# A change to a kernel

A Trainium2 kernel in raw Bass. Each change is traced through the code before it is run; then its result is given, and at the end why.

## The inputs

From the reference program:

~~~python
kernel_name = 'mk_perceiver_d2_seqx_r4_52f1ef'
~~~

The reference program's inputs, by name, type and shape:

~~~text
x: float32 [8, 64, 256]
ctx_1024: float32 [8, 1024, 256]
mask_BxSxS2_bk0: bool [8, 64, 1024]
L0_xattn_Wq: float32 [256, 256]
L0_xattn_Wkv: float32 [512, 256]
L0_xattn_Wo: float32 [256, 256]
L0_xattn_nbias: float32 [1]
L0_attn_W_B: float32 [256, 256]
L0_attn_b_B: float32 [256]
L0_attn_W_C: float32 [256, 256]
L0_attn_b_C: float32 [256]
L0_attn_W_dt1: float32 [256, 64]
L0_attn_b_dt1: float32 [64]
L0_attn_W_dt2: float32 [64, 256]
L0_attn_b_dt2: float32 [256]
L0_attn_omega_base: float32 [256]
L0_attn_D: float32 [256]
L0_attn_W_out: float32 [256, 256]
L0_attn_b_out: float32 [256]
L0_ffn_q_w: float32 [256, 256]
L0_ffn_q_b: float32 [256]
L0_ffn_k_w: float32 [256, 128]
L0_ffn_k_b: float32 [128]
L0_ffn_v_w: float32 [256, 128]
L0_ffn_v_b: float32 [128]
L0_ffn_o_w: float32 [256, 256]
L0_ffn_o_b: float32 [256]
L0_ffn_router_w: float32 [256, 8]
L0_ffn_router_b: float32 [8]
L0_ffn_w1: float32 [8, 256, 512]
L0_ffn_b1: float32 [8, 512]
L0_ffn_w2: float32 [8, 512, 256]
L0_ffn_b2: float32 [8, 256]
L1_xattn_w_q: float32 [256, 1024]
L1_xattn_w_k: float32 [256, 1024]
L1_xattn_w_v: float32 [256, 1024]
L1_xattn_w_o: float32 [1024, 256]
L1_attn_Wq: float32 [256, 512]
L1_attn_bq: float32 [512]
L1_attn_Wk: float32 [256, 512]
L1_attn_bk: float32 [512]
L1_attn_Wv: float32 [256, 512]
L1_attn_bv: float32 [512]
L1_attn_Wo: float32 [512, 256]
L1_attn_bo: float32 [256]
L1_attn_alpha: float32 [8, 64]
L1_attn_aug_param: float32 [1, 8, 64]
L1_attn_ln_scale: float32 [256]
L1_attn_ln_bias: float32 [256]
L1_ffn_Wg: float32 [256, 8]
L1_ffn_bg: float32 [8]
L1_ffn_W1: float32 [8, 256, 1024]
L1_ffn_b1: float32 [8, 1024]
L1_ffn_W2: float32 [8, 1024, 256]
L1_ffn_b2: float32 [8, 256]
~~~

## The kernel

This version passes the check below. Parts that the changes do not touch are left out, as marked.

~~~python
import concourse.bass as bass
from concourse import mybir
from contextlib import ExitStack
F32 = mybir.dt.float32
F32R = mybir.dt.float32r
BF16 = mybir.dt.bfloat16
U8 = mybir.dt.uint8
ALU = mybir.AluOpType
ACT = mybir.ActivationFunctionType
AX = mybir.AxisListType.X
P = 128
B, T, D = 8, 64, 256
NT = B * T
TT = NT // P
DC = D // P
S = 1024
# ... lines 17 to 35 left out
    def step(ins, wait=True):
# ... lines 37 to 41 left out
class Core:
    def __init__(self, nc, ctx):
        self.nc, self.ctx, self.sems = nc, ctx, []
        self.x = self.sb("resid", [P, TT, D])
        self.xn = self.sb("xn", [P, TT, D])
        self.xnT = self.sb("xnT", [P, DC, NT])
        self.ident = self.sb("ident", [P, P])
# ... lines 49 to 51 left out
        self.std = self.sb("std", [P, TT])
        self.rstd = self.sb("rstd", [P, TT])
        self.newton = self.sb("newton", [P, TT])
        self.psum = ctx.enter_context(nc.psum_tensor("ps", [P, 4096], F32))
        self.ps = [self.psum[:, 1024 * i:1024 * i + 1024] for i in range(4)]
# ... lines 57 to 65 left out
    def warm(self, bank, count):
        for _ in range(count):
            self.nc.tensor.matmul(self.bank(bank)[:, 0:P], self.ident[:], self.ident[:], start=True, stop=True)
    def bank(self, i):
        return self.ps[i // 2][:, 512 * (i % 2):512 * (i % 2) + 512]
class Norm:
    def __init__(self, core, tag):
        self.c = core
        self.var = core.sem(tag + "_ln_var")
        self.std = core.sem(tag + "_ln_std")
        self.xn = core.sem(tag + "_xn_ready")
        self.xnT_psum = core.sem(tag + "_xnT_psum")
        self.xnT = core.sem(tag + "_xnT_ready")
    def vector_stats(self, step, src, first=0):
        c, nc = self.c, self.c.nc
        for j in range(first, TT):
            step(nc.vector.bn_stats(c.stats[:, j, :], src[:, j, :]), j == TT - 1)
        for j in range(TT):
            step(nc.vector.bn_aggr(c.meanvar[:, j, :], c.stats[:, j, :]), j == TT - 1)
    def vector_norm(self, eng, step, src, dst, eps, ready, first=0):
        c, nc = self.c, self.c.nc
        self.vector_stats(step, src, first)
        nc.vector.tensor_scalar(c.vareps[:], c.meanvar[:, :, 1], eps, None, ALU.add).then_inc(self.var, 1)
        self.vector_rstd(eng, step)
        for j in range(TT):
            nc.vector.tensor_scalar(dst[:, j, :], src[:, j, :], c.meanvar[:, j, 0:1], c.rstd[:, j:j + 1],
                                    ALU.subtract, ALU.mult).then_inc(ready, 1)
    def vector_rstd(self, eng, step):
        c, nc = self.c, self.c.nc
        eng.wait_ge(self.std, 1)
        step(nc.vector.reciprocal(c.rstd[:], c.std[:]))
        step(nc.vector.tensor_tensor(c.newton[:], c.rstd[:], c.rstd[:], ALU.mult))
        step(nc.vector.scalar_tensor_tensor(c.newton[:], c.newton[:], -0.5, c.vareps[:], ALU.mult, ALU.mult))
        step(nc.vector.scalar_tensor_tensor(c.rstd[:], c.newton[:], 1.5, c.rstd[:], ALU.add, ALU.mult))
    def vector(self, eng, step, first=0):
        c, nc = self.c, self.c.nc
        self.vector_norm(eng, step, c.x, c.xn, LN_EPS, self.xn, first)
        self.vector_transposed(eng)
# ... lines 104 to 109 stand in the diff
        eng.wait_ge(self.var, 1)
        nc.scalar.activation(c.std[:], c.vareps[:], ACT.Sqrt).then_inc(self.std, 1)
    def scalar(self, eng):
        c, nc = self.c, self.c.nc
        self.scalar_std(eng)
# ... lines 115 to 128 stand in the diff
            eng.wait_ge(self.xn, j + 1)
            for k in range(DC):
                last = nc.tensor.transpose(c.bank(k)[:, j * P:(j + 1) * P], c.xn[:, j, k * P:(k + 1) * P],
                                           c.ident[:])
            last.then_inc(self.xnT_psum, 1)
def product3(nc, out, a, b, start, stop, skip=False):
    for n, (i, j) in enumerate(((0, 0), (0, 1), (1, 0))):
        last = nc.tensor.matmul(out, a[i], b[j], start=start and n == 0, stop=stop and n == 2,
                                skip_group_check=skip)
    return last
def xattn0(core, x_d, ctxT_d, maskT_d, wqT_d, wkvT_d, woT_d, nbias_d):
    nc = core.nc
    H, HD = 16, 16
    HC = P // HD
    RT, HR = 4, 2
    NU, NP = 4, 4
    PIECES = 8
    LAST = B * KT
    BIG = 1e30
    with ExitStack() as ctx:
        sb = lambda name, shape, dt=F32: core.sb("a_" + name, shape, dt, ctx)
        sem = lambda name: core.sem("a_" + name)
        wq = sb("wq", [P, DC, D])
        wkv = sb("wkv", [P, DC, 2 * D])
        wkv_hi, wkv_lo = sb("wkv_hi", [P, DC, 2 * D], F32R), sb("wkv_lo", [P, DC, 2 * D], F32R)
        wo = sb("wo", [P, 4, D])
        nb = sb("nb", [P, 1])
        ctxT = sb("ctxT", [P, DC, S])
        ctx_hi = [sb(f"ctx_hi{i}", [P, DC, S], F32R) for i in range(2)]
        ctx_lo = [sb(f"ctx_lo{i}", [P, DC, S], F32R) for i in range(2)]
        kT = [sb(f"kT{i}", [P, DC, S]) for i in range(2)]
        v = [sb(f"v{i}", [P, KT, H, 2 * HD]) for i in range(2)]
        spread = sb("spread", [P, 4, 32])
        qT = sb("qT", [P, DC, NT])
# ... lines 163 to 187 left out
        norm = Norm(core, "a")
        ident, x = core.ident, core.x
# ... lines 190 to 222 left out
        def _(pool):
            g = nc.gpsimd
            step = stepper(pool, pool_step)
            step(g.memset(ident[:], 0.0))
            g.affine_select(out=ident[:], in_=ident[:], compare_op=ALU.not_equal, fill=1.0, base=0,
# ... lines 228 to 242 left out
        def _(act):
            A = nc.scalar
            def split_first(h, c):
                half = slice(512 * h, 512 * h + 512)
                act.wait_ge(ctx_in[h], 16)
                A.copy(ctx_hi[0][:, c, half], ctxT[:, c, half]).then_inc(hi_ready, 1)
            def split(b, c):
# ... lines 250 to 252 left out
                A.copy(ctx_hi[b % 2][:, c, :], ctxT[:, c, :]).then_inc(hi_ready, 1)
# ... lines 254 to 259 left out
            def evict(m):
                b, n = m // PIECES, m % PIECES
                act.wait_ge(kv_psum, m + 1)
                bank = core.bank(4 + n % 2)
                if n < 4:
                    c, h = n % 2, n // 2
                    if b >= 2:
                        act.wait_ge(s_psum, KT * (b - 1))
                    A.copy(kT[b % 2][:, c, 512 * h:512 * h + 512], bank).then_inc(kv_ready, 1)
                else:
                    if b >= 2:
                        act.wait_ge(pv, KT * (b - 1))
                    A.copy(v[b % 2][:, 2 * (n - 4):2 * (n - 4) + 2, :, 0:HD],
                           bank.rearrange("p (k h d) -> p k h d", k=2, h=H)).then_inc(kv_ready, 1)
            def numerators(b):
                act.wait_ge(pv, KT * (b + 1))
                if b >= 1:
                    act.wait_ge(o_ready, b)
                A.copy(num[:], core.bank(6 + b % 2)[:, 0:256].rearrange("p (h t) -> p h t", t=T)
                       ).then_inc(num_ready, 1)
            def squares(n):
                act.wait_ge(u_ready, n + 1)
                if n >= NP:
                    act.wait_ge(pv, n - NP + 1)
                A.activation(pr[:, n % NP, :], u[:, n % NU, :], ACT.Square, bias=nb[:],
                             scale=HD ** -0.5).then_inc(p_ready, 1)
            act.wait_ge(ident_ready, 1)
            A.activation(dummy[:], ident[:, 0:1], ACT.Sqrt)
            act.wait_ge(wk_in, 16)
            A.copy(wkv_hi[:, :, 0:D], wkv[:, :, 0:D]).then_inc(w_hi, 1)
            for h in range(2):
                for c in range(DC):
                    split_first(h, c)
            act.wait_ge(wv_in, 16)
            A.copy(wkv_hi[:, :, D:2 * D], wkv[:, :, D:2 * D]).then_inc(w_hi, 1)
            evict(0)
            evict(1)
# ... lines 297 to 303 stand in the diff
            evict(7)
            for c in range(DC):
                act.wait_ge(q_psum, c + 1)
                A.copy(qT[:, c, :], core.bank(2 + c)).then_inc(q_ready, 1)
            act.wait_ge(const, 1)
            act.wait_ge(q_ready, DC)
            queries(0)
            evict(PIECES)
            act.wait_ge(w_in, 32)
            squares(0)
            evict(PIECES + 1)
            squares(1)
            evict(PIECES + 2)
            split(2, 0)
            for b in range(B):
                for j in range(KT // 2):
                    if j == 0 and b > 0:
                        numerators(b - 1)
                    for i in range(2):
                        n = KT * b + 2 * j + 2 + i
                        if n < LAST:
                            squares(n)
                    for m in ahead(b, j):
                        evict(m)
                    if j == 0 and b + 2 < B:
                        split(b + 2, 1)
                    if j == 3 and b + 3 < B:
                        split(b + 3, 0)
                    if j == 1 and b + 1 < B:
                        queries(b + 1)
            numerators(B - 1)
        @block.vector
        def _(dve):
            V = nc.vector
# ... lines 338 to 352 left out
            def limits(b):
                dve.wait_ge(mask_in, 16 * b + 16)
                V.tensor_scalar(big[:], mask_u8[:], -BIG, BIG, ALU.mult, ALU.add).then_inc(mask_read, 1)
                dve.wait_ge(mask_read, b + 1)
                V.tensor_scalar(cap[b % 2][:], bc(big[:], 2, DC * HR), floor[:], None, ALU.add).then_inc(cap_ready, 1)
            def clamp(n):
                b, k = n // KT, n % KT
                dve.wait_ge(s_psum, 2 * (n // 2) + 2)
                if k == 0:
                    dve.wait_ge(cap_ready, b + 1)
                if n >= NU:
                    dve.wait_ge(p_ready, n - NU + 1)
                side = slice(256 * (n % 2), 256 * (n % 2) + 256)
                V.scalar_tensor_tensor(u[:, n % NU, :].rearrange("p (r w) -> p r w", r=RT),
                                       core.psum[:, 0:2048].rearrange("p (r w) -> p r w", r=RT)[:, :, side], floor[:],
                                       bc(cap[b % 2][:, k, :, :].rearrange("p h t -> p (h t)"), 1, RT), ALU.max,
                                       ALU.min).then_inc(u_ready, 1)
            def normalize(b, parts=1):
                dve.wait_ge(den_psum, b + 1)
                step(V.tensor_scalar(den[:], core.bank(6 + b % 2)[:, 256:512].rearrange("p (h t) -> p h t", t=T), 1e-32,
                                     None, ALU.add))
                for i in range(parts):
                    heads = slice(4 // parts * i, 4 // parts * i + 4 // parts)
                    step(V.reciprocal(den[:, heads, :], den[:, heads, :]))
                    V.tensor_tensor(oT[:, heads, b, :], num[:, heads, :], den[:, heads, :], ALU.mult
                                    ).then_inc(o_ready, 1)
            def residual(j):
                dve.wait_ge(y_psum, j + 1)
                V.tensor_tensor(x[:, 2 * j:2 * j + 2, :], x[:, 2 * j:2 * j + 2, :],
                                core.bank(4 + j).rearrange("p (j d) -> p j d", d=D), ALU.add).then_inc(x_out, 1)
            remainder_weights(0)
            for h in range(2):
                for c in range(DC):
                    remainder_first(h, c)
# ... lines 387 to 393 stand in the diff
            step(V.tensor_scalar(floor[:], nb[:], -float(HD ** 0.5), None, ALU.mult))
            limits(0)
            clamp(0)
            clamp(1)
            for b in range(B):
                for j in range(KT // 2):
                    for i in range(2):
                        n = KT * b + 2 * j + 2 + i
                        if n < LAST:
                            clamp(n)
                    if j < DC and b + 2 < B:
                        remainder(b + 2, j)
                    if j == 2 and b + 1 < B:
                        limits(b + 1)
                    if j == 3 and b > 0:
                        normalize(b - 1)
            residual(0)
            dve.wait_ge(x_out, 1)
            for j in range(2):
                V.bn_stats(core.stats[:, j, :], x[:, j, :])
            normalize(B - 1, 2)
            residual(1)
        @block.tensor
        def _(pe):
            t = nc.tensor
            w2 = (wkv_hi, wkv_lo)
            def piece(m):
                b, n = m // PIECES, m % PIECES
                c2 = (ctx_hi[b % 2], ctx_lo[b % 2])
                bank = core.bank(4 + n % 2)
                if b == 0 and n in (0, 2):
                    pe.wait_ge(lo_ready, DC * (n // 2) + DC)
                elif b > 0 and n == 0:
                    pe.wait_ge(lo_ready, split_count(b, DC - 1))
# ... lines 428 to 499 left out
            pe.wait_ge(norm.xnT, DC)
            pe.wait_ge(w_in, 32)
            for c in range(DC):
                for k in range(DC):
                    last = t.matmul(core.bank(2 + c), wq[:, k, c * P:(c + 1) * P], core.xnT[:, k, :],
# ... lines 505 to 542 left out
def memory0(core, a):
# ... lines 544 to 548 left out
    with ExitStack() as ctx:
# ... lines 550 to 556 left out
        t1 = sb("t1", [RANK + 1, NT])
# ... lines 558 to 565 left out
        retT = sb("retT", [P, DC, NT])
# ... lines 567 to 578 left out
        norm = Norm(core, "b")
        x, xn, xnT = core.x, core.xn, core.xnT
# ... lines 581 to 596 left out
        def _(pool):
# ... lines 598 to 613 left out
            pool.wait_ge(norm.xn, TT)
            step(g.tensor_tensor(base[:], xn[:], bc(skip[:], 1, TT), ALU.mult))
            g.tensor_tensor(base[:], base[:], x[:], ALU.add).then_inc(base_ready, 1)
        @block.scalar
        def _(act):
            A = nc.scalar
            norm.scalar(act)
            A.activation(dummy[:], core.ident[:, 0:1], ACT.Exp)
# ... lines 622 to 625 left out
            for h in range(HALVES):
# ... lines 627 to 629 left out
                A.activation(part(ez, h), part(ez, h), ACT.Exp, scale=-1.0).then_inc(ez_ready, 1)
# ... lines 631 to 640 left out
            for h in range(HALVES):
                act.wait_ge(retT_psum, h + 1)
                A.copy(retT[:, :, 2 * P * h:2 * P * h + 2 * P],
                       core.bank(h).rearrange("p (c n) -> p c n", c=DC)).then_inc(retT_ready, 1)
        @block.vector
        def _(dve):
# ... lines 647 to 680 left out
            for h in range(HALVES):
                dve.wait_ge(b_psum, h + 1)
                step(V.tensor_tensor(part(content, h), sums(4, h), part(xn, h), ALU.mult), h == 1)
# ... lines 684 to 700 left out
        def _(pe):
# ... lines 702 to 718 left out
            for c in range(DC):
                last = t.matmul(core.bank(2)[0:RANK, :], wdt1[:, c, :], xnT[:, c, :], start=c == 0, stop=c == DC - 1)
# ... lines 721 to 732 left out
            for j in range(TT):
                last = project(4, xnT, wB, j)
# ... lines 735 to 741 left out
            for j in range(TT):
                last = project(6, xnT, wC, j)
# ... lines 744 to 752 left out
            def transposes(h):
                pe.wait_ge(ret_ready, h + 1)
                for c in range(DC):
                    for j in range(2):
                        last = t.transpose(core.bank(h)[:, P * (2 * c + j):P * (2 * c + j) + P],
                                           mr[:, 2 * h + j, c * P:(c + 1) * P], core.ident[:])
# ... lines 759 to 773 left out
class Gate:
    def __init__(self, core, ctx, tag, top, scale):
# ... lines 776 to 783 left out
        self.wT = sb("_gate_wT", [E, NT])
# ... lines 785 to 818 left out
        last = V.scalar_tensor_tensor(w[:], self.rank[:], float(self.top), p[:], ALU.is_lt, ALU.mult)
# ... lines 820 to 828 left out
    def scalar(self, act):
        A = self.c.nc.scalar
        act.wait_ge(self.shifted, 1)
        A.activation(self.p[:], self.p[:], ACT.Exp).then_inc(self.exp, 1)
# ... lines 833 to 840 left out
class Experts:
    LAG, RH, RG = 2, 4, 4
    def __init__(self, core, ctx, tag, gate, hidden, func, in_ready, in_count):
# ... lines 844 to 854 left out
        self.inp = [sb(f"_in_{n}", [P, DC, NT], F32R) for n in ("hi", "lo")]
        self.h = sb("_h", [P, self.RH, NT])
        self.hp = [sb(f"_h_{n}", [P, self.RG, NT], F32R) for n in ("hi", "lo")]
# ... lines 858 to 907 left out
            body(e)
    def wait_slot(self, engine, sem, e, f, ring):
        wait_if_positive(engine, sem, self.NF * e + f + 1 - ring)
    def high(self, act, e, i):
        raw, (hi, _) = self.parts()[i]
        NF, HF = self.NF, self.HF
        act.wait_ge(self.inn[i], 16 * e + 16)
        if not isinstance(e, int) or e > 0:
            act.wait_ge(self.h_psum if i < 2 else self.y, NF * e - (NF - HF if i % 2 == 0 else 0))
        self.c.nc.scalar.copy(hi[:], raw[:]).then_inc(self.hi[i], 1)
    def scalar_first(self, act):
        for i in (0, 2, 1, 3):
            self.high(act, 0, i)
    def scalar(self, act, inT):
        A, NF = self.c.nc.scalar, self.NF
        def body(e):
            for f in range(NF):
                n = NF * e + f
                act.wait_ge(self.h_psum, n + 1)
                self.wait_slot(act, self.h_lo, e, f, self.RH)
                bias = self.b1[:, e, f:f + 1] if isinstance(e, int) else self.b1[:, bass.ds(e, 1), f]
                A.activation(self.h[:, f % self.RH, :], self.c.bank(f % 4), self.func,
                             bias=bias).then_inc(self.h_ready, 1)
                act.wait_ge(self.h_ready, n + 1)
                self.wait_slot(act, self.y, e, f, self.RG)
                A.copy(self.hp[0][:, f % self.RG, :], self.h[:, f % self.RH, :]).then_inc(self.h_hi, 1)
                if f < 2 and (not isinstance(e, int) or e > 0):
                    self.high(act, e, (1, 3)[f])
                if f >= NF - 2 and (not isinstance(e, int) or e < E - 1):
                    self.high(act, e + 1, (0, 2)[f - NF + 2])
        act.wait_ge(self.in_ready, self.in_count)
        A.copy(self.inp[0][:], inT[:]).then_inc(self.in_hi, 1)
        self.gate.scalar(act)
        act.wait_ge(self.b_in, 32)
# ... lines 942 to 947 stand in the diff
            dve.wait_ge(self.h_hi, self.NF * e + f + 1)
            V.tensor_tensor(self.hp[1][:, f % self.RG, :], self.h[:, f % self.RH, :],
                            self.hp[0][:, f % self.RG, :].bitcast(F32), ALU.subtract).then_inc(self.h_lo, 1)
        def accumulate(e):
            dve.wait_ge(self.y, self.NF * e + self.NF)
            wait_if_positive(dve, self.y_read, TT * e)
            for j in range(TT):
                weight = self.gate.w[:, j, e:e + 1] if isinstance(e, int) else self.gate.w[:, j, bass.ds(e, 1)]
                V.scalar_tensor_tensor(x[:, j, :], self.c.bank(4 + j)[:, 0:D], weight, x[:, j, :], ALU.mult,
                                       ALU.add).then_inc(self.y_read, 1)
        def body(e):
            for f in range(self.NF):
                if f == 1 and (not isinstance(e, int) or e > 0):
                    accumulate(e - 1)
                low(e, f)
        dve.wait_ge(self.in_hi, 1)
        V.tensor_tensor(self.inp[1][:], inT[:], self.inp[0][:].bitcast(F32), ALU.subtract).then_inc(self.in_lo, 1)
        self.gate.vector(dve, step)
        each(dve, E, body)
        dve.wait_ge(self.y_read, TT * (E - 1))
        for i in range(2):
            dve.wait_ge(self.bias_psum, i + 1)
            V.tensor_tensor(x[:, 2 * i:2 * i + 2, :], x[:, 2 * i:2 * i + 2, :],
                            self.c.bank(1 + i).rearrange("p (j d) -> p j d", d=D), ALU.add
                            ).then_inc(self.bias_read, 1)
        dve.wait_ge(self.bias_read, 2)
        for j in range(TT + 1):
            if j < TT:
                dve.wait_ge(self.y_tile, j + 1)
                V.scalar_tensor_tensor(x[:, j, :], self.c.bank(4 + j)[:, 0:D], self.gate.w[:, j, E - 1:E], x[:, j, :],
                                       ALU.mult, ALU.add).then_inc(self.x_done, 1)
            if j >= 1:
                dve.wait_ge(self.x_done, j)
                V.bn_stats(self.c.stats[:, j - 1, :], x[:, j - 1, :]).then_inc(self.x_stats, 1)
        dve.wait_ge(self.x_stats, TT)
    def tensor(self, pe):
# ... lines 984 to 1021 left out
        for j in range(TT):
            last = t.transpose(self.c.bank(0)[0:E, j * P:(j + 1) * P], self.gate.w[:, j, :], self.c.ident[:])
# ... lines 1024 to 1074 left out
def ffn0(core, a):
# ... lines 1076 to 1082 left out
    with ExitStack() as ctx:
        sem = lambda name: core.sem("c_" + name)
        mlaT = core.sb("c_mlaT", [P, DC, NT], F32, ctx)
# ... lines 1086 to 1088 left out
        norm = Norm(core, "c")
        x, xn, xnT = core.x, core.xn, core.xnT
        with ExitStack() as inner:
# ... lines 1092 to 1096 left out
            qT, kT = sb("qT", [P, NT]), sb("kT", [P, NT])
# ... lines 1098 to 1102 left out
            ao, aoT = sb("ao", [P, TT, H, HD]), sb("aoT", [P, NT])
# ... lines 1104 to 1126 left out
            def _(pool):
# ... lines 1128 to 1142 left out
                pool.wait_ge(norm.xn, TT)
                g.tensor_tensor(x[:], x[:], xn[:], ALU.add).then_inc(x_hs, 1)
                mixture.prepare_gpsimd(pool)
            @block.scalar
            def _(act):
                A = nc.scalar
                norm.scalar_std(act)
                A.activation(dummy[:], core.ident[:, 0:1], ACT.Exp)
# ... lines 1151 to 1157 left out
                def exponentials(j):
                    act.wait_ge(s_shifted, j + 1)
                    A.activation(pr[:, j, :, :], pr[:, j, :, :], ACT.Exp, scale=HD ** -0.5
                                 ).then_inc(p_ready, 1)
                def turned(j):
                    for half in range(2):
# ... lines 1164 to 1166 left out
                        A.copy(pT[:, j % 2, 512 * half:512 * half + 512], core.bank(4 + half)).then_inc(pT_ready, 1)
# ... lines 1168 to 1171 left out
                def projected(half):
                    cols = slice(NT // 2 * half, NT // 2 * half + NT // 2)
# ... lines 1174 to 1178 left out
                def values(b):
                    act.wait_ge(v_psum, b + 1)
                    for g in range(2):
                        half = slice(T * g, T * g + T)
                        A.copy(vd[half, 4 * b:4 * b + 4, :, g, 0:HD], vp(b)[half, :, :, g, :]).then_inc(vd_ready, 1)
# ... lines 1184 to 1228 left out
            def _(pe):
                t = nc.tensor
                def project(bank, w):
                    for c in range(DC):
                        last = t.matmul(core.bank(bank), w[:, c, :], xnT[:, c, :], start=c == 0, stop=c == DC - 1)
                    return last
                def values(b):
                    for g in range(2):
                        for c in range(DC):
                            last = t.matmul(core.ps[2][T * g:T * g + T, b * P:(b + 1) * P],
                                            xnT[:, c, b * T:b * T + T], wv[:, c, :], start=c == 0,
# ... lines 1240 to 1254 left out
                def transposes(j):
                    pe.wait_ge(p_ready, j + 1)
                    for half in range(2):
# ... lines 1258 to 1261 left out
                        for h in range(4 * half, 4 * half + 4):
                            last = t.transpose(core.ps[2][:, h * P:(h + 1) * P],
                                               pr[:, j, 2 * h:2 * h + 2, :].rearrange("p h t -> p (h t)"),
                                               core.ident[:])
# ... lines 1266 to 1279 left out
                def turn(j):
# ... lines 1281 to 1283 left out
                    t.transpose(core.bank(7)[:, j * P:(j + 1) * P], ao[:, j, :, :].rearrange("p h d -> p (h d)"),
                                core.ident[:]).then_inc(oT_psum, 1)
                def output(half):
                    pe.wait_ge(s_shifted, TT - 1)
                    pe.wait_ge(oT_ready, 2 * half + 2)
                    cols = slice(NT // 2 * half, NT // 2 * half + NT // 2)
# ... lines 1290 to 1321 left out
def xattn1(core, a, finished, early):
# ... lines 1323 to 1326 left out
    x, xn, xnT = core.x, core.xn, core.xnT
    with ExitStack() as ctx:
        qc = core.sb("e_qc", [P, DC, B, H * T], F32, ctx)
        both = core.sb("e_raw", [P, DC * S + KT * D], F32, ctx)
# ... lines 1331 to 1342 left out
        norm = Norm(core, "e")
# ... lines 1344 to 1353 left out
        def act_queries(b, half):
            cols = slice(HALF * P * half, HALF * P * (half + 1))
            nc.scalar.copy(qb[0][:, :, cols], queries_of(b, half)).then_inc(qb_hi, 1)
# ... lines 1357 to 1367 left out
        def act_exponentials(act, b, p):
            act.wait_ge(max_ready, HP * b + p + 1)
            nc.scalar.activation(pr[:, p % NPR, :], core.ps[p % 2][:], ACT.Exp, bias=negmax[:, p:p + 1],
# ... lines 1371 to 1394 left out
        with ExitStack() as inner:
            sb = lambda name, shape, dt=F32: core.sb("e_" + name, shape, dt, inner)
            sem = lambda name: core.sem("e_" + name)
            wq, wk = early.w1, sb("wk", [P, HP, D])
            wk2 = [sb("wk_" + n, [P, HP, D], F32R) for n in ("hi", "lo")]
            q2 = [sb("q_" + n, [P, HP, NT], F32R) for n in ("hi", "lo")]
            wq_in, wk_in, wk_hi, wk_lo = sem("wq_in"), sem("wk_in"), sem("wk_hi"), sem("wk_lo")
            q_psum, q_hi, q_lo = sem("q_psum"), sem("q_hi"), sem("q_lo")
            c_psum, c_act, c_dve, dve_step = sem("c_psum"), sem("c_act"), sem("c_dve"), sem("dve_step")
            block = inner.enter_context(nc.Block())
            NB = 4
            EARLY = 22
            @block.sync
            def _(sp):
                sp.dma_start(wq[:], a["L1_xattn_w_q"].rearrange("(c p) o -> p c o", p=P)).then_inc(wq_in, 16)
                sp.dma_start(wk[:], a["L1_xattn_w_k"].rearrange("(p r) d -> r p d", r=P)).then_inc(wk_in, 16)
                load_features(sp, 0)
                load_keys(sp, 0)
            @block.gpsimd
            def _(pool):
                nc.clear_and_free_semaphores(finished)
                for i in range(2):
                    pool.wait_ge(wk_hi, i + 1)
                    ps = slice(HALF * i, HALF * (i + 1))
                    nc.gpsimd.tensor_tensor(wk2[1][:, ps, :], wk[:, ps, :], wk2[0][:, ps, :].bitcast(F32),
                                            ALU.subtract).then_inc(wk_lo, 1)
                pool_features(pool, 0)
            def into(u):
                h, c = u // DC, u % DC
                return qc[:, c, :, h * T:(h + 1) * T]
            @block.scalar
            def _(act):
                def high(p):
                    act.wait_ge(q_psum, p + 1)
                    nc.scalar.copy(q2[0][:, p, :], core.bank(2 + p % 2)).then_inc(q_hi, 1)
                def evict(u):
                    act.wait_ge(c_psum, u + 1)
# ... lines 1432 to 1437 stand in the diff
                        act.wait_ge(wk_in, 16)
                        ps = slice(HALF * p, HALF * (p + 1))
                        nc.scalar.copy(wk2[0][:, ps, :], wk[:, ps, :]).then_inc(wk_hi, 1)
                    elif p < 4:
                        act.wait_ge(t_in, 16)
                        nc.scalar.copy(cT[0][:, p - 2, :], rawT[:, p - 2, :]).then_inc(t_hi, 1)
                for half in range(2):
                    for u in range(H * half, H * (half + 1), 2):
                        evict(u)
                        if u == EARLY + 4:
                            act_exponentials(act, 0, 0)
                    act.wait_ge(c_act, HP * (half + 1))
                    act.wait_ge(c_dve, HP * (half + 1))
                    act_queries(0, half)
            @block.vector
            def _(dve):
                norm.vector(dve, stepper(dve, dve_step), TT)
                for p in range(HP):
                    dve.wait_ge(q_hi, p + 1)
                    nc.vector.tensor_tensor(q2[1][:, p, :], core.bank(2 + p % 2), q2[0][:, p, :].bitcast(F32),
                                            ALU.subtract).then_inc(q_lo, 1)
                for half in range(2):
                    for u in range(H * half + 1, H * (half + 1), 2):
                        dve.wait_ge(c_psum, u + 1)
                        nc.vector.tensor_scalar(into(u), core.bank(4 + u % NB).rearrange("p (b q) -> p b q", b=B),
                                                HD ** -0.5, None, ALU.mult).then_inc(c_dve, 1)
                        if u == EARLY + 1:
                            dve_maximum(dve, 0, 0)
                        if u == EARLY + 7:
                            dve_divide(dve, 0, 0)
                    dve.wait_ge(c_dve, HP * (half + 1))
                    dve_queries(dve, 0, half)
            @block.tensor
            def _(pe):
# ... lines 1472 to 1481 left out
                for p in range(HP):
                    if p >= 2:
                        pe.wait_ge(q_lo, p - 1)
                    for c in range(DC):
                        last = nc.tensor.matmul(core.bank(2 + p % 2), wq[:, c, p * P:(p + 1) * P], xnT[:, c, :],
# ... lines 1487 to 1496 left out
        with ExitStack() as inner:
# ... lines 1498 to 1504 left out
            o2 = [q[:].rearrange("p c n -> p (c n)").rearrange("p (r n) -> p r n", n=NT) for q in qb]
# ... lines 1506 to 1538 left out
            def _(act):
                def context_features(b):
                    act.wait_ge(t_in, 16 * b + 16)
                    wait_if_positive(act, s_psum, HP * b)
                    for c in range(DC):
                        nc.scalar.copy(cT[0][:, c, :], rawT[:, c, :]).then_inc(t_hi, 1)
                def context_keys(b):
                    act.wait_ge(n_in, 16 * b + 16)
                    wait_if_positive(act, o_psum, HP * b)
                    for i in range(2):
                        ks = slice(KT // 2 * i, KT // 2 * (i + 1))
                        nc.scalar.copy(cN[0][:, ks, :], raw[:, ks, :]).then_inc(n_hi, 1)
# ... lines 1551 to 1553 left out
                def high(b, p):
# ... lines 1555 to 1558 left out
                    nc.scalar.copy(pT[0][:, g, :, P * (p % 2):P * (p % 2) + P],
                                   core.ps[2][:].rearrange("p (k n) -> p k n", n=P)).then_inc(pT_hi, 1)
                def outputs(b, g):
# ... lines 1562 to 1564 left out
                    nc.scalar.copy(dst, core.bank(6 + g % 2).rearrange("p (c n) -> p c n", c=DC)
                                   ).then_inc(o_read, 1)
                def attended(p):
                    act.wait_ge(v_psum, p + 1)
                    nc.scalar.copy(o2[0][:, p % 4, :], core.bank(p % 4)).then_inc(oT_act, 1)
                def batch(b):
                    more = not isinstance(b, int) or b < B - 1
                    high(b, 1)
                    context_keys(b)
                    high(b, 2)
                    exponentials(b, 3)
                    exponentials(b, 4)
                    for p in range(3, HP):
                        high(b, p)
                        if p + 2 < HP:
                            exponentials(b, p + 2)
                        if p == 4:
                            outputs(b, 0)
                            if more:
                                act.wait_ge(s_psum, HP * b + HALF)
                                act_queries(b + 1, 0)
                        if p == 5 and more:
                            context_features(b + 1)
                        if p == 6:
                            outputs(b, 1)
                    if more:
                        act_queries(b + 1, 1)
                    outputs(b, 2)
                    if more:
                        exponentials(b + 1, 0)
                        high(b + 1, 0)
                        exponentials(b + 1, 1)
                        exponentials(b + 1, 2)
                    else:
                        act.wait_ge(v_in, 32)
                        nc.scalar.copy(wo2[0], wo[:]).then_inc(wo_hi, 1)
                        attended(0)
                    outputs(b, 3)
                high(0, 0)
                exponentials(0, 1)
                exponentials(0, 2)
# ... lines 1606 to 1611 stand in the diff
                    dve.wait_ge(pT_hi, HP * b + p + 1)
                    g = (p // 2) % 2
                    cols = slice(P * (p % 2), P * (p % 2) + P)
                    nc.vector.tensor_tensor(pT[1][:, g, :, cols], core.ps[2][:].rearrange("p (k n) -> p k n", n=P),
                                            pT[0][:, g, :, cols].bitcast(F32), ALU.subtract).then_inc(pT_lo, 1)
                def batch(b):
                    more = not isinstance(b, int) or b < B - 1
                    low(b, 0)
                    dve_divide(dve, b, 1)
                    dve_maximum(dve, b, 2)
                    dve_divide(dve, b, 2)
                    low(b, 1)
                    dve_maximum(dve, b, 3)
                    low(b, 2)
                    dve_divide(dve, b, 3)
                    dve_maximum(dve, b, 4)
                    for p in range(3, HP):
                        if p + 1 < HP:
                            dve_divide(dve, b, p + 1)
                        low(b, p)
                        if p + 2 < HP:
                            dve_maximum(dve, b, p + 2)
                        if p == 4 and more:
                            dve_queries(dve, b + 1, 0)
                    if more:
                        dve_maximum(dve, b + 1, 0)
                        dve_queries(dve, b + 1, 1)
                        dve_divide(dve, b + 1, 0)
                        dve_maximum(dve, b + 1, 1)
                dve_maximum(dve, 0, 1)
                each(dve, B, batch)
                for p in range(HP):
                    dve.wait_ge(oT_act, p + 1)
# ... lines 1645 to 1656 left out
            def _(pe):
                def transposes(b, p):
                    pe.wait_ge(p_ready, HP * b + p + 1)
                    wait_if_positive(pe, pT_lo, HP * b + p)
                    for k in range(KT):
                        last = nc.tensor.transpose(core.ps[2][:, k * P:(k + 1) * P],
                                                   pr[:, p % NPR, k * P:(k + 1) * P], core.ident[:])
# ... lines 1664 to 1734 left out
def attn1(core, a, mixture):
# ... lines 1736 to 1740 left out
    x, xn, xnT = core.x, core.xn, core.xnT
    with ExitStack() as ctx:
# ... lines 1743 to 1749 left out
        carry = sb("carry", [P, NT])
        dcarry = sb("dcarry", [P, HC, NT])
        sel, share = sb("sel", [P, HC, H]), sb("share", [P, P])
        selT = sb("selT", [H, HC, P])
        wide = lambda name: sb(name, [P, HC, NT])
        q, prod, v, u, st, sig = wide("q"), wide("prod"), wide("v"), wide("u"), wide("st"), wide("sig")
        at, mx, sm = sb("at", [P, TT, H]), sb("mx", [P, TT]), sb("sm", [P, TT])
        atT = sb("atT", [H, NT])
# ... lines 1758 to 1762 left out
        decay_ready, q_ready, prod_ready, v_ready, sig_ready = (sem("decay_ready"), sem("q_ready"),
                                                                sem("prod_ready"), sem("v_ready"),
                                                                sem("sig_ready"))
        s_psum, shifted, exp_ready, at_ready = sem("s_psum"), sem("shifted"), sem("exp_ready"), sem("at_ready")
        atT_psum, atT_ready, row_psum, o_ready = (sem("atT_psum"), sem("atT_ready"), sem("row_psum"),
                                                  sem("o_ready"))
        y_psum, x_out, rest_ready, x_stats = sem("y_psum"), sem("x_out"), sem("rest_ready"), sem("x_stats")
        last_ready = sem("last_ready")
        norm, norm2 = Norm(core, "h"), Norm(core, "i")
        Y = lambda j: core.bank(Y_BANKS[j])[:, 0:D]
        block = ctx.enter_context(nc.Block())
        @block.sync
        def _(sp):
            def load(dst, src, sem):
                sp.dma_start(dst[:], a["L1_attn_" + src].rearrange("(c p) o -> p c o", p=P)).then_inc(sem, 16)
            load(wq, "Wq", q_in)
            for dst, src in ((bq, "bq"), (bk, "bk"), (bv, "bv"), (alpha, "alpha"), (aug, "aug_param")):
                sp.dma_start(dst[:], a["L1_attn_" + src]).then_inc(w_in, 16)
            load(wk, "Wk", k_in)
            load(wv, "Wv", v_in)
            load(wo, "Wo", o_in)
            for dst, src in ((bo, "bo"), (lns, "ln_scale"), (lnb, "ln_bias")):
                sp.dma_start(dst[:], a["L1_attn_" + src].partition_broadcast(P)).then_inc(end_in, 16)
            mixture.prepare_sync(sp)
        WEIGHTS = 16 * 5
        @block.gpsimd
        def _(pool):
            g = nc.gpsimd
            step = stepper(pool, pool_step)
            g.memset(share[:], 1.0 / P).then_inc(const, 1)
            step(g.memset(carry[:], 1.0))
            g.memset(carry[:].rearrange("p (b t) -> p b t", t=T)[:, :, 0:1], 0.0).then_inc(const, 1)
            step(g.memset(sel[:], 1.0))
            step(g.affine_select(out=sel[:], in_=sel[:], compare_op=ALU.is_ge, fill=0.0, base=0,
# ... lines 1797 to 1802 stand in the diff
            g.affine_select(out=selT[:], in_=selT[:], compare_op=ALU.is_ge, fill=0.0, base=HD - 1,
                            pattern=[[-2 * HD, HC], [-1, P]], channel_multiplier=HD).then_inc(const, 1)
            pool.wait_ge(decay_ready, 1)
            pool.wait_ge(const, 2)
            for c in range(HC):
# ... lines 1808 to 1814 stand in the diff
                pool.wait_ge(state, c + 1)
                g.tensor_tensor(prod[:, c, :], u[:, c, :], sig[:, c, :], ALU.add).then_inc(o_ready, 1)
            mixture.prepare_gpsimd(pool)
        @block.scalar
        def _(act):
            A = nc.scalar
            norm.scalar(act)
            act.wait_ge(w_in, WEIGHTS)
            A.activation(decay[:], alpha[:], ACT.Sigmoid).then_inc(decay_ready, 1)
            for c in range(HC):
                act.wait_ge(q_psum, c + 1)
                A.activation(q[:, c, :], core.bank(2 + c % 2), ACT.Identity, bias=bq[:, c:c + 1]).then_inc(q_ready, 1)
            for c in range(HC):
                act.wait_ge(q_ready, c + 1)
                A.activation(sig[:, c, :], q[:, c, :], ACT.Sigmoid, scale=aug[:, c:c + 1]).then_inc(sig_ready, 1)
            act.wait_ge(shifted, 1)
            A.activation(at[:], at[:], ACT.Exp, scale=HD ** -0.5).then_inc(exp_ready, 1)
            for c in range(HC):
                act.wait_ge(v_psum, c + 1)
                A.activation(v[:, c, :], core.bank(6 + c % 2), ACT.Identity, bias=bv[:, c:c + 1]).then_inc(v_ready, 1)
                if c == 0:
                    act.wait_ge(atT_psum, 1)
                    A.copy(atT[:], core.bank(1)[0:H, :]).then_inc(atT_ready, 1)
            norm2.scalar_std(act)
        @block.vector
        def _(dve):
            V = nc.vector
            step = stepper(dve, dve_step)
            norm.vector(dve, step, TT)
            dve.wait_ge(w_in, WEIGHTS)
            dve.wait_ge(decay_ready, 1)
            step(V.tensor_scalar(rest[:], decay[:], -1.0, 1.0, ALU.mult, ALU.add))
            for c in range(HC):
                dve.wait_ge(k_psum, c + 1)
# ... lines 1849 to 1891 left out
        def _(pe):
            t = nc.tensor
            norm.tensor(pe, 10)
            def project(w, first_bank, done, read, start, end):
                for c in range(start, end):
                    if c >= 2:
                        pe.wait_ge(read, c - 1)
                    for i in range(DC):
                        last = t.matmul(core.bank(first_bank + c % 2), w[:, i, c * P:(c + 1) * P], xnT[:, i, :],
# ... lines 1901 to 1923 left out
            for j in range(TT):
                last = t.transpose(core.bank(1)[0:H, j * P:(j + 1) * P], at[:, j, :], core.ident[:])
# ... lines 1926 to 1971 left out
class Routed:
# ... lines 1973 to 1975 left out
    def __init__(self, core, ctx, tag, weights, norm, out_d, early):
        self.c, self.tag, self.norm, self.out_d, self.early = core, tag, norm, out_d, early
# ... lines 1978 to 1980 left out
        self.EXTRA = (NT - 1) // self.BS
# ... lines 1982 to 2055 left out
        last = self.NP - 1
# ... lines 2057 to 2059 left out
    def run(self):
        core, nc, norm, tag = self.c, self.c.nc, self.norm, self.tag
        x, xn, xnT = core.x, core.xn, core.xnT
# ... lines 2063 to 2067 left out
        with ExitStack() as ctx:
# ... lines 2069 to 2080 left out
            mineT = sb("_mineT", [E, NT])
# ... lines 2082 to 2088 left out
            permT = [sb(f"_permT{i}", [P, NT], F32R) for i in range(2)]
            diag, slotrow = sb("_diag", [P, TT, P]), sb("_slotrow", [P, NT])
# ... lines 2091 to 2094 left out
            whole = [xnT[:, i, 0:D] for i in range(2)]
            back, place32 = xn, sb("_place32", [P, TT], mybir.dt.uint32)
            early, VIA = self.early, NP - self.early.DIRECT
            place_ready, y_out, y_back = sem("place_ready"), [sem("y_out_even"), sem("y_out_odd")], [sem(f"y_back_{i}") for i in range(2)]
            xr = [xnT[:, :, D:NT], sb("_xr", [P, 2, D])[:]]
# ... lines 2100 to 2145 left out
            def _(pool):
# ... lines 2147 to 2150 left out
                pool.wait_ge(norm.xn, TT)
                for j in range(TT):
                    g.indirect_dma_start(early.x_rows, rows(j), xn[:, j, :], None).then_inc(x_put, 16)
# ... lines 2154 to 2167 left out
            def _(act):
                A = nc.scalar
                norm.scalar(act)
                act.wait_ge(norm.xn, TT)
                A.copy(xs[0][:], xn[:]).then_inc(xs_hi, 1)
                act.wait_ge(shifted, 1)
                A.activation(ex[:], lg[:], ACT.Exp).then_inc(exped, 1)
                act.wait_ge(mineT_psum, 1)
                A.copy(mineT[:], y_bank[0:E, :]).then_inc(mineT_ready, 1)
                act.wait_ge(row_psum, 1)
                A.copy(slotrow[:], route_bank).then_inc(row_ready, 1)
                def turned(n):
# ... lines 2180 to 2182 left out
                    A.copy(hT[n % 2][:], hT_bank(n).rearrange("p (f n) -> p f n", f=4)).then_inc(hT_ready, 1)
                def high(p):
                    act.wait_ge(y_psum, min(2 * p + 2, NCH))
                    if p < VIA:
                        if p >= 2:
                            act.wait_ge(y_out[p % 2], 16 * (p // 2))
                        A.copy(whole[p % 2], y_bank[:, 0:D]).then_inc(y_hi, 1)
# ... lines 2190 to 2192 left out
                    A.copy(y[p % 2][0][:], y_bank[:, 0:D]).then_inc(y_hi, 1)
# ... lines 2194 to 2203 left out
            def _(dve):
# ... lines 2205 to 2208 left out
                V.tensor_tensor(xs[1][:], xn[:], xs[0][:].bitcast(F32), ALU.subtract).then_inc(xs_lo, 1)
# ... lines 2210 to 2250 left out
                for j in range(TT):
                    V.tensor_scalar(diag[:, j, :], core.ident[:], slot[:, j:j + 1], None,
# ... lines 2253 to 2299 left out
            def _(pe):
# ... lines 2301 to 2303 left out
                for j in range(TT):
                    for c in range(DC):
                        last = t.matmul(route_bank[:, j * E:(j + 1) * E], xnT[:, c, j * P:(j + 1) * P],
# ... lines 2307 to 2333 left out
                def gather_rows(g):
                    pe.wait_ge(x_in[g - 2], 16)
                    pe.wait_ge(xg_ready, g)
                    for c in range(DC):
                        for i in range(2):
                            last = t.transpose(gather_bank[:, 2 * P * c + P * i:2 * P * c + P * i + P],
                                               xr[g - 2][:, i, c * P:(c + 1) * P], core.ident[:])
# ... lines 2341 to 2357 left out
                def turn(n):
# ... lines 2359 to 2363 left out
                    for f in range(4):
                        last = t.transpose(hT_bank(n)[:, P * f:P * f + P], h[n % 2][:, f * P:(f + 1) * P], core.ident[:])
# ... lines 2366 to 2423 left out
        norm = Norm(core, "j")
# ... lines 2425 to 2430 left out
        core = Core(nc, ctx)
# ... lines 2432 to 2439 left out
def layout(inputs):
# ... lines 2441 to 2443 left out
    a["x"] = a["x"].reshape(NT, D)
# ... lines 2445 to 2457 left out
def kernel(**inputs):
# ... lines 2459 to 2464 left out
    out = nc.dram_tensor("out_x", (NT, D), F32, kind="ExternalOutput").ap()
# ... lines 2466 to 2468 left out
~~~

## The check

Each version is built for the chip and then run in the instruction-level simulator with its race detector on. The run must end, and the outputs must be finite and agree with the reference within bounds. A version can fail by a data race, a semaphore race, a deadlock, NaN or inf, wrong values, a read of memory that it has not written, or a refusal by the build. The simulator fills memory that was never written with NaN and refuses most reads of bytes that still belong to an earlier tile. The race detector takes semaphore waits and drains, with what follows from them, as order. Queue order serves between TensorE's matmuls and transposes, except in the row-tile case below; on another engine it does not order a compute instruction's write after an earlier compute instruction's read, whatever the distance. It also counts as data races, when nothing orders them, two engines on one PSUM bank and 32-partition quadrant, reads included; two matmuls from different row tiles of one tiling mode into one bank and quadrant; and two Pool instructions in which different Q7 cores both read or both write the same 16 partitions, the cores being counted from each operand's start partition. A wait on an engine's compute instruction covers its earlier compute instructions. Most reads of SBUF or PSUM bytes last written under another tensor's name are refused, padding included.

## Change 1, to the kernel above

~~~diff
--- before.py
+++ after.py
@@ -104,6 +104,10 @@
     def vector_transposed(self, eng):
         c, nc = self.c, self.c.nc
         eng.wait_ge(self.xnT_psum, TT)
+        nc.vector.tensor_copy(c.xnT[:, 1, NT // 2:], c.bank(3)[:, 0:NT // 2]).then_inc(self.xnT, 1)
+    def vector_bank(self, eng):
+        c, nc = self.c, self.c.nc
+        eng.wait_ge(self.xnT_psum, TT)
         nc.vector.tensor_copy(c.xnT[:, 1, :], c.bank(1)).then_inc(self.xnT, 1)
     def scalar_std(self, eng):
         c, nc = self.c, self.c.nc
@@ -115,14 +119,31 @@
         self.scalar_transposed(eng)
     def scalar_transposed(self, eng):
         c, nc = self.c, self.c.nc
+        eng.wait_ge(self.xnT_psum, TT // 2)
+        for k in range(DC):
+            nc.scalar.copy(c.xnT[:, k, 0:NT // 2], c.bank(k)[:, 0:NT // 2])
+        eng.wait_ge(self.xnT_psum, TT)
+        nc.scalar.copy(c.xnT[:, 0, NT // 2:], c.bank(2)[:, 0:NT // 2]).then_inc(self.xnT, 1)
+    def scalar_bank(self, eng):
+        c, nc = self.c, self.c.nc
         eng.wait_ge(self.xnT_psum, TT)
         nc.scalar.copy(c.xnT[:, 0, :], c.bank(0)).then_inc(self.xnT, 1)
+    def load_table(self, function):
+        self.c.nc.scalar.activation(self.c.std[:, 0:1], self.c.ident[:, 0:1], function)
     def tensor(self, eng, warm=12, between=0):
         c, nc = self.c, self.c.nc
         c.warm(7, warm)
-        self.tensor_turn(eng)
+        self.tensor_turn_halves(eng)
         c.warm(7, between)
         eng.wait_ge(self.xnT, DC)
+    def tensor_turn_halves(self, eng):
+        c, nc = self.c, self.c.nc
+        for j in range(TT):
+            eng.wait_ge(self.xn, j + 1)
+            for k in range(DC):
+                last = nc.tensor.transpose(c.bank(k + 2 * (j // 2))[:, j % 2 * P:j % 2 * P + P],
+                                           c.xn[:, j, k * P:(k + 1) * P], c.ident[:])
+            last.then_inc(self.xnT_psum, 1)
     def tensor_turn(self, eng):
         c, nc = self.c, self.c.nc
         for j in range(TT):
@@ -297,7 +318,7 @@
             norm.scalar_std(act)
             for m in range(2, 6):
                 evict(m)
-            norm.scalar_transposed(act)
+            norm.scalar_bank(act)
             for c in range(DC):
                 split(1, c)
             evict(6)
@@ -387,7 +408,7 @@
             remainder_weights(1)
             dve.wait_ge(x_in, 16)
             norm.vector_norm(dve, step, x, core.xn, LN_EPS, norm.xn)
-            norm.vector_transposed(dve)
+            norm.vector_bank(dve)
             for c in range(DC):
                 remainder(1, c)
             dve.wait_ge(w_in, 32)
@@ -942,6 +963,7 @@
         each(act, E, body)
         act.wait_ge(self.gate.wT_psum, 1)
         A.copy(self.gate.wT[:], self.c.bank(0)[0:E, :]).then_inc(self.gate.wT_ready, 1)
+        A.activation(self.c.std[:, 0:1], self.c.ident[:, 0:1], ACT.Sqrt)
     def vector(self, dve, step, inT):
         V, x = self.c.nc.vector, self.c.x
         def low(e, f):
@@ -1432,6 +1454,7 @@
                     nc.scalar.mul(into(u), core.bank(4 + u % NB).rearrange("p (b q) -> p b q", b=B),
                                   HD ** -0.5).then_inc(c_act, 1)
                 norm.scalar(act)
+                norm.load_table(ACT.Exp)
                 for p in range(HP):
                     high(p)
                     if p < 2:
@@ -1606,6 +1629,7 @@
                 each(act, B, batch)
                 for p in range(1, HP):
                     attended(p)
+                norm.load_table(ACT.Sqrt)
             @block.vector
             def _(dve):
                 def low(b, p):
@@ -1797,6 +1821,7 @@
                                  pattern=[[2 * HD, HC], [-HD, H]], channel_multiplier=1))
             g.affine_select(out=sel[:], in_=sel[:], compare_op=ALU.is_ge, fill=0.0, base=HD - 1,
                             pattern=[[-2 * HD, HC], [HD, H]], channel_multiplier=-1).then_inc(const, 1)
+            pool.wait_ge(norm.xn, TT)
             step(g.memset(selT[:], 1.0))
             step(g.affine_select(out=selT[:], in_=selT[:], compare_op=ALU.is_ge, fill=0.0, base=0,
                                  pattern=[[2 * HD, HC], [1, P]], channel_multiplier=-HD))
@@ -1808,7 +1833,6 @@
                 g.tensor_scalar(dcarry[:, c, :], carry[:], decay[:, c:c + 1], None,
                                 ALU.mult).then_inc(rest_ready, 1)
             pool.wait_ge(end_in, 48)
-            pool.wait_ge(norm.xn, TT)
             g.tensor_tensor(x[:], x[:], bc(lnb[:], 1, TT), ALU.add).then_inc(x_biased, 1)
             pool.wait_ge(sig_ready, HC)
             for c in range(HC - 1):
~~~

### Trace

1. The hunks in order.
   - `vector_transposed` now copies only `c.bank(3)[:, 0:256]` into `xnT[:, 1, 256:]` and increments `xnT`. The old body becomes `vector_bank`.
   - `scalar_transposed` now waits `xnT_psum` at 2, copies banks 0 and 1 (cols 0:256) into `xnT[:, 0:2, 0:256]`, waits at 4 and copies bank 2. The old body becomes `scalar_bank`.
   - `load_table` is new: an activation of `ident[:, 0:1]` into `core.std[:, 0:1]`.
   - `tensor` calls the new `tensor_turn_halves`, on banks 0 to 3.
   - `xattn0` swaps to `scalar_bank` on ACT and `vector_bank` on DVE.
   - `Experts.scalar` ends with a Sqrt into `std[:, 0:1]`.
   - `xattn1` loads Exp after `norm.scalar(act)` and Sqrt at the end of the second block's ACT stream.
   - `attn1` moves `pool.wait_ge(norm.xn, TT)` ahead of the `selT` memset.

2. The index arithmetic of the turn: NT = 512, TT = 4, DC = 2, P = 128. The bank is `k + 2 * (j // 2)` and the column `j % 2 * P`.
   - j=0: banks 0, 1, cols 0:128. j=1: banks 0, 1, cols 128:256. j=2: banks 2, 3, cols 0:128. j=3: banks 2, 3, cols 128:256.
   - Readers: bank k cols 0:256 goes to `xnT[:, k, 0:256]`, which is tokens of j=0,1 for chunk k. Bank 2 (k=0, j=2,3) goes to `xnT[:, 0, 256:]` and bank 3 (k=1) to `xnT[:, 1, 256:]`.
   - All four quarters of `xnT` are written once, with the same contents as the single-bank form. Every column read was written by a transpose.

3. Can ACT meet PE on a bank? `last.then_inc(self.xnT_psum, 1)` fires once per j, so 2 means j=0 and j=1 are complete; the Trainium skill's TensorE page says matmuls complete in program order, so k=0 is covered by the increment on k=1. From there PE writes only banks 2 and 3, while ACT reads banks 0 and 1. ACT touches bank 2 and DVE bank 3 only after `xnT_psum` reaches 4, when PE is through with them. PE may then run `c.warm(7, between)`, on bank 7. ACT may still be on bank 0 or 1 while DVE reads bank 3: distinct banks. No pair collides.

4. The first two ACT copies carry no increment. Does a later PE read of `xnT[:, :, 0:256]`, or a rewrite of banks 0 and 1, have order? `xnT` receives +1 from ACT on the bank 2 copy and +1 from DVE on bank 3. The wait `eng.wait_ge(self.xnT, DC)` needs 2, hence both. The check states that a wait on an engine's compute instruction covers its earlier compute instructions, so the uncounted copies are covered. No reading of 2 can come from other increments in that Norm.

5. Among the later users of banks 2 and 3 in the same blocks, `memory0` projects into `core.bank(2)[0:RANK, :]`, `xattn1` into `core.bank(2 + p % 2)`, and `attn1` runs `project` after `norm.tensor(pe, 10)`. Each reads `xnT`, hence follows the wait at 2, which covers the ACT read of bank 2 and the DVE read of bank 3. Work of earlier blocks in those banks lies behind the block ends; how a Block closes is in no printed line.

6. Do the callers pair up? `xattn0` keeps a whole-bank turn on ACT and DVE; its PE stream waits `pe.wait_ge(norm.xnT, DC)` itself, a wait that `tensor` would already contain, which points to a direct `tensor_turn` call. That call is among lines 428 to 499, left out. `memory0`, `xattn1`, `attn1` and `Routed` show `norm.scalar(act)`, `xattn1` and `attn1` show `norm.vector`, and `attn1` shows `norm.tensor`. `ffn0` calls `scalar_std` and its remaining turn lines are left out. No printed caller mixes the two layouts.

7. ACT now writes `xnT[:, :, 0:256]` earlier, at j=1 rather than j=3. Could something still read the old `xnT`? In these blocks the printed reads of `xnT` are PE projections behind the `xnT` wait. `Routed` reuses `xnT` as `whole` and `xr`, but `high(p)` waits on `y_psum` and follows `norm.scalar` on ACT. Readers from previous blocks finished with them. Nothing printed overlaps.

8. `load_table(ACT.Exp)` in `xattn1` writes `std[:, 0:1]`, which DVE reads in `nc.vector.reciprocal(c.rstd[:], c.std[:])`. Queue order would not help across engines, so the chain matters.
   - The ACT stream has passed `eng.wait_ge(self.xnT_psum, TT)` in `scalar_transposed`.
   - That count comes from PE after `eng.wait_ge(self.xn, j + 1)` up to 4.
   - `xn` is incremented by DVE `tensor_scalar` instructions issued after the reciprocal, itself stepped.
   - So the read precedes the overwrite. The earlier ACT write of `std` precedes it too, through `self.std`.
   - `self.c.std` is the core tensor `[P, TT]`, not the semaphore `Norm.std`. `ident` is initialised in the first block.

9. The two Sqrt loads. In `Experts.scalar` the write comes after `act.wait_ge(self.gate.wT_psum, 1)`; `wT_psum` follows the transposes of `gate.w`, made by DVE in `gate.vector`, so even a norm in the same block would have its reciprocal behind it. In `xattn1` the write sits in the second block, after `attended`, while the norm's reads were in the first. The next norm's `scalar_std` rewrites all four columns of `std` before incrementing its own semaphore, so a clobbered column 0 (values 0 or 1) reaches no consumer. Operands are SBUF fp32 on ACT, legal and finite. Both functions are already used in this kernel.

10. The moved Pool wait: can it close a cycle? `norm.xn` reaching 4 needs DVE's `norm.vector(dve, step, TT)`, first in its stream, and ACT's `scalar_std`, first in its own. Neither waits on `const`, `selT` or anything from Pool. PE starts with `norm.tensor(pe, 10)`, which needs only `ident` and `xn`. So Pool is released, then makes `selT`, and the consumers of `const` come later. The protected write `g.tensor_tensor(x[:], x[:], bc(lnb[:], 1, TT), ALU.add)` still follows the wait on the Pool queue, so DVE's reads of `x` are finished. The order closes.

11. Transposes into two columns of one bank: each overwrites its own columns. The Trainium skill's PSUM page says clearing written-bits leaves the data, and nothing accumulates here. Four banks in place of two add no PSUM allocation, since `ps` is one tensor. The copies read 256 fp32 columns, within a bank.

12. Weighing. The riskiest new access is the pair of uncounted ACT copies from banks 0 and 1 while PE still turns j=2,3; it is closed by `eng.wait_ge(self.xnT_psum, TT // 2)` with the bank index `k + 2 * (j // 2)`, and on the consumer side by `eng.wait_ge(self.xnT, DC)`. Next comes the overwrite of `std`, closed by the `xnT_psum` wait at TT. What remains is the unseen choice of turn, as in `xattn0` and `ffn0`. The forecast is that the version passes.

Verdict before the run: it passes the check (chance of passing: 88 in 100).

### Result

The version passed the check. It also gave the right result on a Trainium2 chip.

## Why change 1 passed

A near version failed with a data race:

~~~text
PsumBankConflict: PSUM bank conflict (core 0): Activation READ(ps) and the earlier PE WRITE(ps) both use PSUM bank 0, partitions 0-31, and nothing orders them: the earlier instruction is PE instruction #2187 and engine Activation is only synchronized with PE instructions through #2186.
Prior Instruction I-3647 :  PE Matmult wait:S[b_xn_ready]>=3 out=[dt.float32@ps_set+256:[[4096, 128], [1, 128]]] in=[dt.float32@ident_set:[[128, 128], [1, 128]], dt.float32@xn_set+512:[[1024, 128], [1, 128]]] start_tensor_calc=True stop_tensor_calc=True is_transpose=True tile_size=(128, 128) tile_position=(0, 0) 
[cut]
~~~

From that version to this one:

~~~diff
--- before.py
+++ after.py
@@ -105,5 +105,5 @@
         c, nc = self.c, self.c.nc
         eng.wait_ge(self.xnT_psum, TT)
-        nc.vector.tensor_copy(c.xnT[:, 1, NT // 2:], c.bank(1)[:, NT // 2:]).then_inc(self.xnT, 1)
+        nc.vector.tensor_copy(c.xnT[:, 1, NT // 2:], c.bank(3)[:, 0:NT // 2]).then_inc(self.xnT, 1)
     def vector_bank(self, eng):
         c, nc = self.c, self.c.nc
@@ -124,5 +124,5 @@
             nc.scalar.copy(c.xnT[:, k, 0:NT // 2], c.bank(k)[:, 0:NT // 2])
         eng.wait_ge(self.xnT_psum, TT)
-        nc.scalar.copy(c.xnT[:, 0, NT // 2:], c.bank(0)[:, NT // 2:]).then_inc(self.xnT, 1)
+        nc.scalar.copy(c.xnT[:, 0, NT // 2:], c.bank(2)[:, 0:NT // 2]).then_inc(self.xnT, 1)
     def scalar_bank(self, eng):
         c, nc = self.c, self.c.nc
@@ -134,7 +134,15 @@
         c, nc = self.c, self.c.nc
         c.warm(7, warm)
-        self.tensor_turn(eng)
+        self.tensor_turn_halves(eng)
         c.warm(7, between)
         eng.wait_ge(self.xnT, DC)
+    def tensor_turn_halves(self, eng):
+        c, nc = self.c, self.c.nc
+        for j in range(TT):
+            eng.wait_ge(self.xn, j + 1)
+            for k in range(DC):
+                last = nc.tensor.transpose(c.bank(k + 2 * (j // 2))[:, j % 2 * P:j % 2 * P + P],
+                                           c.xn[:, j, k * P:(k + 1) * P], c.ident[:])
+            last.then_inc(self.xnT_psum, 1)
     def tensor_turn(self, eng):
         c, nc = self.c, self.c.nc
~~~

The risk is the early copy in `scalar_transposed`: after `eng.wait_ge(self.xnT_psum, TT // 2)` ACT reads `c.bank(k)[:, 0:NT // 2]`, banks 0 and 1, while PE still transposes j=2 and j=3. What keeps it right is the destination `c.bank(k + 2 * (j // 2))[:, j % 2 * P:j % 2 * P + P]`, which sends j=2,3 to banks 2 and 3. Those are read only after `eng.wait_ge(self.xnT_psum, TT)`.

The near version called `tensor_turn`, which writes `c.bank(k)[:, j * P:(j + 1) * P]`. Its message names PE instruction #2187, waiting `b_xn_ready` at 3 (so j=2) and writing `ps` at +256, which is bank 0, columns 256:384. The ACT read is ordered only through #2186. The ACT instruction's columns are not printed; it is likely the k=0 early copy of columns 0:256.

Disjoint columns do not help. The rule, from the check's text and the Trainium skill's PSUM page, is that two engines on one bank and 32-partition quadrant collide whatever the address. The final copies move with the turn, to bank 2 on ACT and bank 3 on DVE.

The trace in hindsight. The forecast was right. Step 3, with the bank map of step 2, decided it: from count 2 on, PE writes only banks 2 and 3. Step 4 closes the uncounted copies by the rule that a wait on an engine's compute instruction covers its earlier compute instructions.

Step 7 has a false phrase: "the printed reads of `xnT` are PE projections". `Routed` also views it as `whole` and `xr`; ACT writes `whole[p % 2]` and PE transposes `xr`. The same step names that reuse. Step 10 says that `norm.tensor(pe, 10)` needs only `ident` and `xn`; `tensor` also ends with `eng.wait_ge(self.xnT, DC)`, but ACT and DVE raise `xnT` without waiting on Pool, so its conclusion stands.

Step 6 rested on left-out lines for the PE turn in `xattn0` and for `ffn0`; steps 5 and 7 leaned on unprinted block ends and earlier readers. The passing run settles these for the simulator, and the chip run gave the right result.

To carry over. When a PSUM evacuation is split so that another engine reads the first half early, check that TensorE's remaining writes go to a different bank or quadrant, or are ordered after that read, because disjoint columns of one bank and quadrant still collide when nothing orders them.
